# A change to a kernel

A Trainium2 kernel in raw Bass. Each change is traced through the code before it is run; then its result is given, and at the end why.

## The inputs

From the reference program:

~~~python
kernel_name = 'mk_flamingo_gated_d2_seqx_r4_a7a548'
~~~

The reference program's inputs, by name, type and shape:

~~~text
x: float32 [16, 256, 256]
ctx_1024: float32 [16, 256, 256]
g_xattn: float32 [2]
g_ffn: float32 [2]
L0_xattn_igate_w: float32 [8, 768]
L0_xattn_igate_b: float32 [8]
L0_xattn_fgate_w: float32 [8, 768]
L0_xattn_fgate_b: float32 [8]
L0_xattn_ln_scale: float32 [256]
L0_ffn_W_fc: float32 [1024, 256]
L0_ffn_b_fc: float32 [1024]
L0_ffn_A_fc: float32 [16, 256]
L0_ffn_B_fc: float32 [1024, 16]
L0_ffn_W_proj: float32 [256, 1024]
L0_ffn_b_proj: float32 [256]
L0_ffn_A_proj: float32 [16, 1024]
L0_ffn_B_proj: float32 [256, 16]
L1_xattn_Wq: float32 [256, 256]
L1_xattn_Wkv: float32 [256, 512]
L1_xattn_Wc: float32 [256, 256]
L1_ffn_router_w: float32 [256, 8]
L1_ffn_router_b: float32 [8]
L1_ffn_w1: float32 [8, 256, 512]
L1_ffn_b1: float32 [8, 512]
L1_ffn_w2: float32 [8, 512, 256]
L1_ffn_b2: float32 [8, 256]
L1_ffn_sw1: float32 [2, 256, 512]
L1_ffn_sb1: float32 [2, 512]
L1_ffn_sw2: float32 [2, 512, 256]
L1_ffn_sb2: float32 [2, 256]
~~~

## The kernel

This version passes the check below. Parts that the changes do not touch are left out, as marked.

~~~python
from contextlib import ExitStack
import numpy as np
import concourse.bass as bass
from concourse import mybir
from concourse.alu_op_type import AluOpType as ALU
F32 = mybir.dt.float32
F32R = mybir.dt.float32r
BF16 = mybir.dt.bfloat16
ACT = mybir.ActivationFunctionType
AX = mybir.AxisListType
RMAX = bass.bass_isa.ReduceOp.max
P = 128
LN_EPS = 1e-5
MLSTM_EPS = 1e-6
ROUND = 1.5 * 2.0 ** 23
QMAX = 127.0
# ... lines 17 to 37 left out
    def __init__(self, engine, semaphore, per, passed=None):
        self.engine, self.semaphore, self.per, self.passed = engine, semaphore, per, passed
# ... lines 40 to 49 left out
def pipeline(engine, count, order, parts, head=3):
    offsets = [offset for _, offset in order]
# ... lines 52 to 63 left out
class Mlstm:
    B, S, D, H = 16, 256, 256, 8
    DH = D // H
    J = S // P
    LO = 32
    HALF = P // 2
class FirstInputs:
    def __init__(self, nc, ctx, sem, ctx_in, ctx_t, ln_scale, ln_s, m_dram):
        S, D, H, J = Mlstm.S, Mlstm.D, Mlstm.H, Mlstm.J
# ... lines 73 to 81 left out
        self.masked, self.built = sem("masked"), sem("built")
# ... lines 83 to 88 left out
    def load_maxima(self, sync):
        for some, loaded in self.halves():
            sync.dma_start(self.mb[:, some, :], self.m_dram[0, some, :].partition_broadcast(P)).then_inc(loaded, 16)
# ... lines 92 to 94 left out
    def fill_values(self, pool):
        DH = Mlstm.DH
        for va in self.va:
            pool.memset(va[:], 0.0).then_inc(self.built, 1)
        pool.wait_ge(self.built, 2)
        for va in self.va:
            pool.memset(va[:, :, :, DH:DH + 1], 1.0).then_inc(self.built, 1)
            pool.memset(va[:, :, :, DH + 1:DH + 2], -1.0).then_inc(self.built, 1)
    def masks(self, pool):
        for some, loaded in self.halves():
            pool.wait_ge(loaded, 16)
            mb = self.mb[:, some, :]
            for out, src in ((mb[:, :, 0:P], mb[:, :, 0:P]), (self.mb_late[:, some, :], mb[:, :, P:Mlstm.S])):
                pool.affine_select(out=out, in_=src, compare_op=ALU.is_ge, fill=1e30, base=0,
                                   pattern=[[0, Mlstm.H // 2], [1, P]], channel_multiplier=-1).then_inc(self.masked, 1)
class LoraWeights:
    LATE = 2
    BANKS = 4
    def __init__(self, nc, ctx, w_fc_t, rank):
        self.ctx = ctx
        def sb(name, shape, dt=F32R):
            return ctx.enter_context(nc.sbuf_tensor("b_" + name, shape, dt))
# ... lines 117 to 141 left out
    def hold_banks(self, nc):
        self.banks = self.ctx.enter_context(nc.psum_tensor("b_banks", [P, self.BANKS, 512], F32))
    def quantise(self, dve, i, k, steps):
        raw = self.raw[i]
        after(dve, steps, k)
        if k == 0:
            ins = dve.tensor_scalar(raw, raw, self.inv[:, i:i + 1], ROUND, ALU.mult, ALU.add)
        elif k == 1:
            ins = dve.tensor_scalar(raw, raw, -ROUND, QMAX, ALU.add, ALU.min)
        else:
            ins = dve.tensor_scalar(self.kept[i], raw, -QMAX - 1.0, None, ALU.max)
        ins.then_inc(steps, 1)
# ... lines 154 to 178 left out
class GateRows:
    HALVES = 2
    LAST = 2
    def __init__(self, nc, ctx, sem, tok_all, ident, m_dram):
        B, S, H, J = Mlstm.B, Mlstm.S, Mlstm.H, Mlstm.J
        def sb(name, shape):
            return ctx.enter_context(nc.sbuf_tensor("ar_" + name, shape, F32))
# ... lines 186 to 196 left out
        self.m_kept = [sem(f"m_kept{k}") for k in range(self.HALVES)]
        self.tok_all, self.ident, self.m_dram = tok_all, ident, m_dram
    def part(self, tile, k):
        return tile[self.N * k:self.N * (k + 1), :]
    def place(self, queue, n, source, placed):
        H, S, LO = Mlstm.H, Mlstm.S, Mlstm.LO
        for at, dst in ((0, self.f), (LO, self.gate_i)):
            for b in range(2):
                row = H * (2 * n + b)
                at_b = Mlstm.HALF * b + at
# ... lines 207 to 223 left out
    def scans(self, dve, k):
# ... lines 225 to 231 left out
        step(dve.tensor_tensor_scan(cs, log_f, self.part(self.zero, k), 0.0, ALU.add, ALU.add))
# ... lines 233 to 237 left out
    def thresholds(self, act, k):
        act.wait_ge(self.max_done, k + 1)
        act.activation(self.part(self.thr, k), self.part(self.small, k), ACT.Exp).then_inc(self.thr_done, 1)
    def turn(self, pe, i, k, out):
        corner = self.ident[self.N * k:self.N * (k + 1), self.N * k:self.N * (k + 1)]
        rows, done = ((self.a, self.a_done), (self.thr, self.thr_done))[i]
        pe.wait_ge(done, k + 1)
        for j in range(Mlstm.J):
            mm = pe.transpose(out[:, j, :], self.part(rows, k)[:, j * P:(j + 1) * P], corner)
        mm.then_inc(self.turned[i], 1)
    def keep_turned(self, dve, i, k, out):
        dve.wait_ge(self.turned[i], k + 1)
        kept = self.tok_all[:, i, :, self.N * k:self.N * (k + 1)]
        if i == 0:
            dve.tensor_copy(kept, out).then_inc(self.tok_done[i], 1)
        else:
            dve.tensor_scalar(kept, out, MLSTM_EPS, None, ALU.add).then_inc(self.tok_done[i], 1)
    def keep_maxima(self, sync, k):
        b = Mlstm.B // self.HALVES
        sync.wait_ge(self.m_done, k + 1)
        sync.dma_start(self.m_dram[b * k:b * (k + 1)].rearrange("b h s -> (b h) s"), self.part(self.m, k)).then_inc(self.m_kept[k], 16)
def phase_mlstm(nc, x_all, tanh_g, ident, half_neg, passed, kept, src, lora, ctx_in, ctx_t, gate_w, gate_b, ln_scale):
    B, S, H, J = Mlstm.B, Mlstm.S, Mlstm.H, Mlstm.J
    with ExitStack() as ctx:
# ... lines 262 to 265 left out
        first = FirstInputs(nc, ctx, sem, ctx_in, ctx_t, ln_scale, lora.ln_s, m_dram)
        rows = GateRows(nc, ctx, sem, tok_all, ident, m_dram)
        lora.hold_zt(nc, kept)
        mlstm_gates(nc, src, x_all, tanh_g, ident, half_neg, ctx_t, gate_w, gate_b, qt_all, rows, lora, first)
        lora.hold_banks(nc)
        mlstm_heads(nc, sem, x_all, tanh_g, ident, half_neg, ctx_in, ctx_t, qt_all, m_dram, tok_all, rows, lora, first)
def mlstm_gates(nc, src, x_all, tanh_g, ident, half_neg, ctx_t, gate_w, gate_b, qt_all, rows, lora, first):
    B, S, D, H, J, LO, HALF = Mlstm.B, Mlstm.S, Mlstm.D, Mlstm.H, Mlstm.J, Mlstm.LO, Mlstm.HALF
# ... lines 274 to 279 stand in the diff
            return ctx.enter_context(nc.sbuf_tensor("ag_" + name, shape, dt))
        def bank(name, shape):
            return ctx.enter_context(nc.psum_tensor("ag_" + name, shape, F32))
        sem = cleared_semaphores(nc, ctx, "ag_")
        gate_raw = sb("gate_raw", [P, 4])
        wg_raw, wg = sb("wg_raw", [P, 6, 2 * H]), sb("wg", [P, 4, HALF])
        gb = sb("gb", [P, 1])
        kt = [sb(f"kt{u}", [P, 2, TOK]) for u in range(STEPS)]
# ... lines 288 to 290 left out
        g_rows = sb("g_rows", [P, (STEPS - 1) * S])
# ... lines 292 to 295 left out
        tz = [[bank(f"tz{u}_{c}", [P, TOK]) for c in range(2)] for u in range(2)]
        g_ps = [bank(f"g{u}", [P, S]) for u in range(2)]
        tok_ps = bank("tok", [P, J, rows.N])
        spare_ps = [bank("spare", [P, P]), tz[0][1]]
        thr_ps = tz[0][0][:, 0:J * rows.N].rearrange("p (j r) -> p j r", j=J)
        filled, tanh_loaded, tanh_done = sem("filled"), sem("tanh_loaded"), sem("tanh_done")
        wg_loaded, gb_loaded, built, ready = sem("wg_loaded"), sem("gb_loaded"), sem("built"), sem("ready")
        x_loaded, kt_loaded = [sem(f"x_loaded{n}") for n in range(STEPS)], [sem(f"kt_loaded{u}") for u in range(STEPS)]
# ... lines 304 to 311 left out
        z_done, tz_done, qt_done, gates_done, rows_done = sem("z_done"), sem("tz_done"), sem("qt_done"), sem("gates_done"), sem("rows_done")
        block = ctx.enter_context(nc.Block())
        xv = src.x.rearrange("b (j p) d -> p (b j) d", p=P)
        SCANNED, PLACED = STEPS // 2, STEPS - 1
# ... lines 316 to 320 left out
        def _(sync):
            def load_x(n):
                sync.dma_start(x_all[:, T * n:T * n + T, :], xv[:, T * n:T * n + T, :]).then_inc(x_loaded[n], 16)
            def load_kt(n):
                sync.dma_start(kt[n][:], ctx_t[:, :, n * TOK:(n + 1) * TOK]).then_inc(kt_loaded[n], 16)
            def place(n):
                sync.wait_ge(rows_done, n + 1)
                place_rows(sync, n)
# ... lines 329 to 338 stand in the diff
            for n in range(2, SCANNED):
                place(n)
            sync.dma_start(lora.raw[1], src.w_pr_t).then_inc(w_loaded[1], 16)
            sync.dma_start(down_raw[:], src.lora_down).then_inc(down_loaded, 16)
# ... lines 343 to 355 stand in the diff
        @block.gpsimd
        def _(pool):
            pool.memset(gb[:], 0.0).then_inc(built, 1)
            pool.memset(wg[:], 0.0).then_inc(built, 1)
            pool.memset(half_neg[:], -0.5).then_inc(filled, 1)
            pool.memset(ident[:], 0.0).then_inc(filled, 1)
            pool.wait_ge(filled, 2)
            pool.affine_select(out=ident[:], in_=ident[:], compare_op=ALU.not_equal, fill=1.0, base=0,
# ... lines 364 to 366 left out
            def rstds(n):
                u = n % 2
                pool.wait_ge(mv_done, T * n + T)
                pool.tensor_scalar(rstd[u][:], mean_var[u][:, :, 1], LN_EPS, None, ALU.add).then_inc(var_eps, 1)
# ... lines 371 to 373 left out
            for n in range(STEPS):
                rstds(n)
            first.masks(pool)
            pool.wait_ge(built, 2)
# ... lines 378 to 380 left out
        def _(act):
            act.dma_start(gate_raw[:], src.gates.partition_broadcast(P)).then_inc(tanh_loaded, 16)
            gate_cols = gate_b.rearrange("(n a) -> n a", a=1)
            act.wait_ge(built, 1)
            for b in range(2):
                for at, g in ((0, H), (LO, 0)):
                    act.dma_start(gb[HALF * b + at:HALF * b + at + H, :], gate_cols[g:g + H, :]).then_inc(gb_loaded, 16)
# ... lines 388 to 390 left out
            def turn(n):
                for c in range(2):
                    act.wait_ge(tz_done, 2 * n + c + 1)
                    act.activation(qt_all[:, c, n * TOK:(n + 1) * TOK], tz[n % 2][c][:], ACT.Copy).then_inc(qt_done, 1)
# ... lines 395 to 397 left out
            act.wait_ge(gb_loaded, 64)
            for n in range(STEPS):
                if n == 6:
# ... lines 401 to 409 stand in the diff
            steps = [0]
            def chained(ins):
                steps[0] += 1
                ins.then_inc(prep, 1)
# ... lines 414 to 461 left out
            def scale_by_tanh():
                dve.wait_ge(tanh_done, 1)
                chained(dve.tensor_scalar(scale[:, 1:2], scale[:, 1:2], tanh_g[:, 2:3], None, ALU.mult))
# ... lines 465 to 479 stand in the diff
                    rows.sizes(dve, 0)
            rows.scans(dve, 0)
            largest(0)
# ... lines 483 to 492 stand in the diff
            dve.wait_ge(down_lo_done, lora.KD + 1)
            dve.wait_ge(up_padded, 1)
            dve.wait_ge(b2_scaled, 1)
        @block.tensor
        def _(pe):
            def turn(n):
                u = n % 2
                pe.wait_ge(z_done, T * n + T)
                after(pe, qt_done, 2 * (n - 1))
                for c in range(2):
                    for t in range(T):
                        mm = pe.transpose(tz[u][c][:, t * P:(t + 1) * P], z[u][:, t, c * P:(c + 1) * P], ident[:])
                    mm.then_inc(tz_done, 1)
            def turn_amax(i):
                pe.wait_ge(amax_wide_done, i + 1)
                pe.transpose(spare_ps[i][:, 0:P], amax_wide[:, i, :], ident[:]).then_inc(amax_turned, 1)
            def context_part(n):
                pe.wait_ge(kt_loaded[n], 16)
                after(pe, rows_done, n - 1)
                for c in range(2):
                    for b in range(2):
                        pe.matmul(g_ps[n % 2][HALF * b:HALF * (b + 1), :], wg[:, 2 + c, :], kt[n][:, c, b * S:(b + 1) * S],
                                  start=(c == 0), stop=False)
            def query_part(n):
                pe.wait_ge(qt_done, 2 * (n + 1))
                for c in range(2):
                    for b in range(2):
                        mm = pe.matmul(g_ps[n % 2][HALF * b:HALF * (b + 1), :], wg[:, c, :], qt_all[:, c, (2 * n + b) * S:(2 * n + b + 1) * S],
# ... lines 521 to 523 left out
            pe.wait_ge(ready, 1)
            for n in range(STEPS):
                context_part(n)
                if n >= 1:
                    query_part(n - 1)
                turn(n)
# ... lines 530 to 537 stand in the diff
    W = S + P
# ... lines 539 to 545 stand in the diff
    MR = 3
    LOW = lora.BANKS - 1
    PAIR = 2
    GROUPS = H * SLOT // P
    GH = H // GROUPS
    with ExitStack() as ctx:
        def sb(name, shape, dt=F32):
            return ctx.enter_context(nc.sbuf_tensor("a_" + name, shape, dt))
# ... lines 554 to 561 left out
        ot = [sb(f"ot{i}", [P, GROUPS, S]) for i in range(R)]
# ... lines 563 to 571 left out
        hp = ctx.enter_context(nc.psum_tensor("a_hp", [P, J, 512], F32))
        hvt = [ctx.enter_context(nc.psum_tensor(f"a_hvt{i}", [P, 512], F32)) for i in range(2)]
        hv = hp[:].rearrange("p j (h d) -> p j h d", d=SLOT)
        tok_ps = hvt[0][:, S:2 * S].rearrange("p (k j r) -> p k j r", k=2, j=J)
        ready = sem("ready")
# ... lines 577 to 582 left out
        ot_done, turned = sem("ot_done"), sem("turned")
# ... lines 584 to 592 left out
        block = ctx.enter_context(nc.Block())
        cv = ctx_in.rearrange("b (j p) d -> b p j d", p=P)
        @block.sync
        def _(sync):
# ... lines 597 to 603 stand in the diff
                sync.dma_start(mb[n % MR][:], m_dram[n].partition_broadcast(P)).then_inc(m_loaded[n % MR], 16)
                after(sync, qk_done, (n - 1) * H)
                sync.dma_start(kt[u][:], ctx_t[:, :, n * S:(n + 1) * S]).then_inc(kt_loaded[u], 16)
                after(sync, va_done, n - 1)
                sync.dma_start(c_raw[u][:], cv[n]).then_inc(c_loaded[u], 16)
        @block.gpsimd
        def _(pool):
            def masks(n):
                u = n % MR
                pool.wait_ge(m_loaded[u], 16 * (n // MR + 1))
                for out, src in ((mb[u][:, :, 0:P], mb[u][:, :, 0:P]), (mb_late[u][:], mb[u][:, :, P:S])):
                    pool.affine_select(out=out, in_=src, compare_op=ALU.is_ge, fill=1e30, base=0,
                                       pattern=[[0, H], [1, P]], channel_multiplier=-1).then_inc(masked, 1)
# ... lines 617 to 621 left out
            def h_rstds(n):
                pool.wait_ge(hz_done, J * n + J)
                pool.tensor_scalar(h_rstd[:], h_mv[:, :, 1], LN_EPS, None, ALU.add).then_inc(h_var_eps, 1)
                pool.wait_ge(h_var_eps, n + 1)
                pool.tensor_tensor(h_rstd[:], h_rstd[:], half_neg[:, 0:J], ALU.pow).then_inc(h_rstd_done, 1)
            def update_x(n):
                pool.wait_ge(h_rstd_done, n + 1)
                for j in range(J):
                    pool.tensor_tensor(hz[:, j, :], hz[:, j, :], h_rstd[:, j:j + 1].broadcast_to([P, D]), ALU.mult).then_inc(scaled, 1)
                for j in range(J):
                    pool.wait_ge(scaled, J * n + j + 1)
                    xs = x_all[:, J * n + j, :]
# ... lines 634 to 642 stand in the diff
                    h_rstds(n - 2)
                    update_x(n - 2)
                if n + 2 < B:
                    masks(n + 2)
                if n + 1 < B:
                    values(n + 1)
                if n == RSTD_AT:
                    pool.wait_ge(b_mv_done, BT)
                    pool.tensor_scalar(b_rstd[:], b_mv[:, :, 1], lora.wide[:, 0:1], lora.wide[:, 1:2], ALU.mult, ALU.add).then_inc(b_var_eps, 1)
# ... lines 652 to 655 left out
        def _(act):
            def keep_outputs(n, g):
# ... lines 658 to 660 left out
                act.activation(ot[u][:, g, :], hvt[g % 2][:, 0:S], ACT.Copy).then_inc(ot_done, 1)
# ... lines 662 to 668 left out
            for n in range(B):
# ... lines 670 to 686 left out
                if n == 1:
                    rows.thresholds(act, 1)
            for g in range(GROUPS):
                if g == GROUPS // 2:
# ... lines 691 to 700 left out
        def _(dve):
            post_step = Chain(dve, post, 3)
            dve.wait_ge(const_loaded, 16)
            dve.tensor_scalar(ln_s[:], ln_s[:], tanh_g[:, 0:1], None, ALU.mult).then_inc(ready, 1)
            def weigh(n, h):
                k = n * H + h
                dve.wait_ge(qk_done, k + PAIR)
                dve.wait_ge(decay_done, 2 * (k + PAIR))
                after(dve, cv_done, k + PAIR - CR)
                at, banks = slice(h, h + PAIR), slice(h % QUAD, h % QUAD + PAIR)
                dve.scalar_tensor_tensor(out=c_mat[:, at, :], in0=qk[:, banks, 0:W], scalar=SCALE, in1=decay[:, at, :],
                                         op0=ALU.mult, op1=ALU.mult).then_inc(c_done, PAIR)
            def normalise(n):
# ... lines 714 to 716 left out
                for i in range(2):
                    post_step(dve.scalar_tensor_tensor(out=nrm[:], in0=hv[:, :, :, DH + i], scalar=MLSTM_EPS,
                                                       in1=nrm[:] if i else thr, op0=ALU.add, op1=ALU.max))
# ... lines 720 to 746 left out
            def one_more(n, half):
                if STATS_AT <= n < STATS_AT + BT:
                    (ffn_aggregate if half else ffn_stat)(n - STATS_AT)
                if Z_AT <= n < Z_AT + BT and half:
# ... lines 751 to 757 stand in the diff
                    if h == 0:
                        rows.scans(dve, 1)
                    elif h < H - PAIR:
                        lora.quantise(dve, 1, h // PAIR, first.w_steps[1])
# ... lines 762 to 765 left out
            for n in range(B):
                for h in range(0, QUAD, PAIR):
                    weigh(n, h)
                    prepare(n, h)
                if n >= 2:
# ... lines 771 to 782 stand in the diff
            for c in range(lora.KD):
                dve.wait_ge(b_zt_hi_done, c + 1)
                dve.tensor_tensor(lora.zt_lo[:, c, :], qk[:, c, :], lora.zt_hi[:, c, :], ALU.subtract).then_inc(b_zt_lo_done, 1)
            normalise(B - 1)
# ... lines 787 to 795 left out
        def _(pe):
# ... lines 797 to 807 left out
            def values(n, g):
                u = n % R
                pe.wait_ge(c_done, n * H + GH * (g + 1))
                after(pe, ot_done, GROUPS * n + g - 1)
# ... lines 812 to 820 left out
            def turn_outputs(n):
                pe.wait_ge(ot_done, GROUPS * (n + 1))
                after(pe, hp_read, n)
                for g in range(GROUPS):
# ... lines 825 to 832 stand in the diff
                if n > 0:
# ... lines 834 to 844 stand in the diff
                    pe.wait_ge(first.built, 3 * R)
                pe.wait_ge(va_done, n + 1)
                for g in range(GROUPS // 2):
                    values(n, g)
            pe.wait_ge(b_z_done, BT)
            pe.wait_ge(c_done, (B - 1) * H + QUAD + PAIR)
            for c in range(lora.KD):
                for t in range(BT):
                    mm = pe.transpose(qk[:, c, t * P:(t + 1) * P], lora.z[:, t, c * P:(c + 1) * P], ident[:])
                mm.then_inc(b_zt_done, 1)
            for g in range(GROUPS // 2, GROUPS):
# ... lines 856 to 868 left out
class AttnInputs:
    J, S, D, H = 2, 256, 256, 16
    FIRST = 3
    HALF, PARTS = 64, 3
# ... lines 873 to 875 left out
    def __init__(self, nc, ctx, kept, t):
        def sb(name, shape, dt=F32):
            return ctx.enter_context(nc.sbuf_tensor("c_" + name, shape, dt, side="right"))
        J, S, D = self.J, self.S, self.D
# ... lines 880 to 900 left out
def phase_lora_ffn(nc, x_all, tanh_g, ident, half_neg, passed, lora, attn):
    D, FF, G, WIDE = lora.D, lora.FF, lora.G, lora.WIDE
    T = 4
    TOK = T * P
# ... lines 905 to 911 left out
    with ExitStack() as ctx:
        def sb(name, shape, dt=F32):
            return ctx.enter_context(nc.sbuf_tensor("b_" + name, shape, dt))
        def bank(name, shape):
            return ctx.enter_context(nc.psum_tensor("b_" + name, shape, F32))
# ... lines 917 to 953 left out
        S = attn.S
# ... lines 955 to 960 left out
        def _(sync):
# ... lines 962 to 977 left out
        def _(act):
# ... lines 979 to 1028 left out
        def _(pool):
            def rstds(n):
                alone(pool, mv_done, n * T + T, passed)
                pool.tensor_scalar(rstd[:], mean_var[:, :, 1], lora.wide[:, 0:1], lora.wide[:, 1:2], ALU.mult, ALU.add).then_inc(var_eps, 1)
                pool.wait_ge(var_eps, n + 1)
                pool.tensor_tensor(rstd[:], rstd[:], half_neg[:, 0:T], ALU.pow).then_inc(rstd_done, 1)
            def bias_x(n):
                pool.wait_ge(z_done, n * T + T)
                for t in range(T):
                    xs = x_all[:, n * T + t, :]
                    pool.tensor_tensor(xs, xs, b2[:], ALU.add).then_inc(x_biased, 1)
            def late_rstds():
                pool.wait_ge(h_mv_done, HT)
                pool.tensor_scalar(h_rstd[:], h_mv[:, :, 1], LN_EPS, None, ALU.add).then_inc(h_var_eps, 1)
                pool.wait_ge(h_var_eps, 1)
                pool.tensor_tensor(h_rstd[:], h_rstd[:], half_neg[:, 0:HT], ALU.pow).then_inc(h_rstd_done, 1)
            def late_update():
# ... lines 1046 to 1049 left out
                for t in range(HT):
                    pool.wait_ge(h_scaled, t + 1)
                    xs = x_all[:, CHUNKS * T - HT + t, :]
                    pool.tensor_tensor(xs, xs, lora.late_hn[:, t, :], ALU.add).then_inc(h_x_done, 1)
            pool.sem_inc(var_eps, 1)
# ... lines 1055 to 1062 stand in the diff
            late_update()
            pool.memset(attn.minus[:], -1.0).then_inc(minus_set, 1)
            pool.wait_ge(c_loaded[0], 16)
            pool.tensor_copy(attn.ct_hi[:], attn.c_raw[0][:]).then_inc(ct_hi_done, 1)
            pool.wait_ge(ct_hi_done, 1)
            pool.tensor_tensor(attn.ct_lo[:], attn.c_raw[0][:], attn.ct_hi[:], ALU.subtract).then_inc(ct_lo_done, 1)
            with pool.Fori(2, CHUNKS - 1) as n:
                rstds(n + 1)
                bias_x(n + 1)
            pool.wait_ge(a_mv_done, AT)
            pool.tensor_scalar(a_rstd[:], a_mv[:, :, 1], LN_EPS, None, ALU.add).then_inc(a_var_eps, 1)
# ... lines 1074 to 1078 left out
        def _(dve):
# ... lines 1080 to 1110 left out
            def add_x(n, t):
# ... lines 1112 to 1114 left out
                dve.scalar_tensor_tensor(out=xs, in0=y[t][:, 0:D], scalar=lora.scale[:, 1:2], in1=xs,
                                         op0=ALU.mult, op1=ALU.add).then_inc(x_added, 1)
# ... lines 1117 to 1217 left out
        def _(pe):
            def transpose_z(n, c):
# ... lines 1220 to 1223 left out
                for t in range(T):
                    mm = pe.transpose(turned[:, t * P:(t + 1) * P], z[:, t, c * P:(c + 1) * P], ident[:])
# ... lines 1226 to 1269 left out
            def first_rows():
                pe.wait_ge(a_z_done, attn.J)
                for c in range(KD):
                    for j in range(attn.J):
                        mm = pe.transpose(halves(turned)[:, c, j * P:(j + 1) * P], attn.z[:, j, c * P:(c + 1) * P], ident[:])
# ... lines 1275 to 1319 left out
            def turn_low2(n, some=range(T)):
                pe.wait_ge(low2_kept, n * T + some.stop)
                for t in some:
                    mm = pe.transpose(turned[:, t * P:(t + 1) * P], low2_rows[:, t, :], ident[:])
# ... lines 1324 to 1335 left out
class RoutedRows:
    TILES = 4
    EARLY = 3
    E, KD, FF = 8, 2, 512
    def __init__(self, nc, ctx, router_w, w1_in):
        def sb(name, shape, dt=F32R):
            return ctx.enter_context(nc.sbuf_tensor("d_" + name, shape, dt))
# ... lines 1343 to 1347 left out
        self.banks = [ctx.enter_context(nc.psum_tensor(f"d_bank{i}", [P, 512], F32)) for i in range(self.EARLY)]
# ... lines 1349 to 1351 left out
def phase_attention(nc, x_all, ident, half_neg, attn, routed):
    B, S, D, H = 16, 256, 256, 16
# ... lines 1354 to 1359 left out
    QUAD = P // OSLOT
# ... lines 1361 to 1368 left out
    with ExitStack() as ctx:
        def sb(name, shape, dt=F32):
            return ctx.enter_context(nc.sbuf_tensor("c_" + name, shape, dt))
# ... lines 1372 to 1386 left out
        def pb(name, shape):
            return ctx.enter_context(nc.psum_tensor("c_" + name, shape, F32))
# ... lines 1389 to 1402 left out
        built = sem("built")
# ... lines 1404 to 1417 left out
        t_done, exp_done, pv_done, ot_done = sem("t_done"), sem("exp_done"), sem("pv_done"), sem("ot_done")
# ... lines 1419 to 1428 left out
        def _(sync):
# ... lines 1430 to 1471 left out
        def _(pool):
# ... lines 1473 to 1478 left out
            def rstds(n):
                pool.wait_ge(mv_done, J * n + J)
                after(pool, z_done, J * n)
                pool.tensor_scalar(rstd[:], mean_var[:, :, 1], LN_EPS, None, ALU.add).then_inc(var_eps, 1)
# ... lines 1483 to 1486 left out
            for i in range(R):
                pool.memset(va[i][:], 1.0).then_inc(built, 1)
# ... lines 1489 to 1501 left out
            pool.tensor_scalar(d_rstd[:], d_mv[:, :, 1], LN_EPS, None, ALU.add).then_inc(d_var_eps, 1)
# ... lines 1503 to 1505 left out
        def _(act):
# ... lines 1507 to 1535 left out
            def keep_outputs(n, g):
                act.wait_ge(pv_done, n * H + QUAD * (g + 1))
                after(act, o_turned, 2 * (n - 1) + g // 2 + 1)
                act.activation(ot[:, g, :], o_ps[:, g % 2, :], ACT.Copy).then_inc(ot_done, 1)
# ... lines 1540 to 1549 left out
            act.wait_ge(built, R)
# ... lines 1551 to 1581 left out
        def _(dve):
# ... lines 1583 to 1628 left out
            def add_x(n):
                dve.wait_ge(out_done, n + 1)
                xs = x_all[:, J * n:J * n + J, :]
                dve.tensor_tensor(xs, xs, odd_bank(n)[:], ALU.add).then_inc(x_done, 1)
# ... lines 1633 to 1703 left out
        def _(pe):
            def transpose_z(n):
# ... lines 1706 to 1708 left out
                for c in range(2):
                    for j in range(J):
                        mm = pe.transpose(even_bank(n)[:, c, j * P:(j + 1) * P], rows(n)[:, j, c * P:(c + 1) * P], ident[:])
# ... lines 1712 to 1752 left out
            def turn_max(n):
# ... lines 1754 to 1757 left out
                for j in range(J):
                    mm = pe.transpose(even_bank(n)[0:2 * H, 0, j * P:(j + 1) * P],
                                      m_tok[:, j].rearrange("p k r h -> p (k r h)").bitcast(F32), ident[:])
# ... lines 1761 to 1775 left out
            def weigh_values(n, g):
                pe.wait_ge(exp_done, n * H + QUAD * (g + 1))
                after(pe, ot_done, QUADS * n + g - 1)
# ... lines 1779 to 1787 left out
            def turn_outputs(n, half):
                pe.wait_ge(ot_done, QUADS * n + 2 * half + 2)
# ... lines 1790 to 1795 left out
                for j in range(J):
                    for a in range(2):
                        mm = pe.transpose(even_bank(n)[:, j, a * P:(a + 1) * P], ot[:, 2 * half + a, j * P:(j + 1) * P], ident[:])
                mm.then_inc(o_turned, 1)
            def turn_y(n):
                pe.wait_ge(y_done, 2 * n + 2)
                for c in range(2):
                    for j in range(J):
                        mm = pe.transpose(even_bank(n)[:, c, j * P:(j + 1) * P], y[:, j, c * P:(c + 1) * P], ident[:])
# ... lines 1805 to 1815 left out
            def routed_turn(r):
# ... lines 1817 to 1821 left out
                for j in range(2):
                    for c in range(routed.KD):
                        mm = pe.transpose(d_zt_ps[r][:, c, j * P:(j + 1) * P], routed.z[:, 2 * r + j, c * P:(c + 1) * P], ident[:])
# ... lines 1825 to 1895 left out
def moe_sizes(x_all, router_w, w2_in):
    class S:
        D, E, NE, FF = 256, router_w.shape[2], w2_in.shape[0], w2_in.shape[2] * P
        TILES = x_all.shape[1]
        T = 2
        TOK = T * P
        CHUNKS = TILES // T
        KD, KF = D // P, FF // P
        TOP = 2
        ROWS = (TILES + T) * P
# ... lines 1906 to 1909 left out
def phase_moe(nc, x_all, tanh_g, ident, half_neg, passed, routed, router_w, router_b, w1_in, b1_in, w2_in, b2_in, out):
    S = moe_sizes(x_all, router_w, w2_in)
# ... lines 1912 to 1914 left out
    with ExitStack() as ctx:
        def sb(name, shape, dt=F32):
            return ctx.enter_context(nc.sbuf_tensor("d_" + name, shape, dt))
        sem = cleared_semaphores(nc, ctx, "d_")
        class M:
# ... lines 1920 to 1934 left out
            banks = routed.banks + [ctx.enter_context(nc.psum_tensor(f"d_bank{i}", [P, 512], F32)) for i in range(routed.EARLY, 8)]
            z_in_loaded = [sem(f"z_in_loaded{u}") for u in range(2)]
            e_loaded = [sem(f"e_loaded{u}") for u in range(2)]
        route = moe_route(nc, S, M, ctx, sem, x_all, tanh_g, ident, half_neg, routed, w1_in, router_b, b1_in, w2_in, z_rows, zt_kept)
        experts = moe_experts(nc, S, M, ctx, sem, route, ident, passed, w1_in, w2_in, b2_in, z_rows, y_rows, zt_kept)
# ... lines 1940 to 1942 left out
        def _(sync):
# ... lines 1944 to 1947 left out
        def _(pool):
# ... lines 1949 to 1952 left out
        def _(act):
# ... lines 1954 to 1957 left out
        def _(dve):
# ... lines 1959 to 1962 left out
        def _(pe):
# ... lines 1964 to 1966 left out
def moe_route(nc, S, M, ctx, sem_of, x_all, tanh_g, ident, half_neg, routed, w1_in, router_b, b1_in, w2_in, z_rows, zt_kept):
    E, NE, KD, KF, FF, D, T, TOK, TOP = S.E, S.NE, S.KD, S.KF, S.FF, S.D, S.T, S.TOK, S.TOP
    TILES, CHUNKS = S.TILES, S.CHUNKS
# ... lines 1970 to 1975 left out
    GT = 4 * T
    GROUPS = TILES // GT
# ... lines 1978 to 1981 left out
    def sb(name, shape, dt=F32):
        return ctx.enter_context(nc.sbuf_tensor("dr_" + name, shape, dt))
# ... lines 1984 to 2010 left out
    both = [sb(f"both{u}", [P, GT + 1, E], BF16) for u in range(2)]
# ... lines 2012 to 2024 left out
    with nc.sbuf_tensor("dr_z", [P, TILES - routed.TILES, D], F32) as z:
# ... lines 2026 to 2033 left out
    small_loaded, shared_loaded, ready = sem("small_loaded"), sem("shared_loaded"), sem("ready")
# ... lines 2035 to 2050 left out
    def on_sync(sync):
# ... lines 2052 to 2054 left out
        def load_expert(group):
            if group == 0:
                sync.wait_ge(ready, 3)
# ... lines 2058 to 2092 left out
        at = [sync.value_load(M.tiles_at[:, 1, u:u + 1], min_val=0, max_val=(E + 1) * S.ROWS - TOK) for u in range(2)]
# ... lines 2094 to 2096 left out
        for u in range(2):
            sync.dma_start(M.z_in[u][:], z_rows[bass.ds(at[u], TOK), :].rearrange("(t p) d -> p t d", p=P)).then_inc(M.z_in_loaded[u], 16)
        for u in range(ZR):
            sync.wait_ge(zt_stored[u], 32 * ((CHUNKS - 1 - u) // ZR + 1))
    def on_gpsimd(pool):
        def rstds(q):
            pool.wait_ge(mv_done, PT * (q + 1))
            pool.tensor_scalar(rstd[q % NR][:], mean_var[q % NR][:, :, 1], LN_EPS, None, ALU.add).then_inc(var_eps, 1)
            pool.wait_ge(var_eps, q + 1)
            pool.tensor_tensor(rstd[q % NR][:], rstd[q % NR][:], half_neg[:, 0:PT], ALU.pow).then_inc(rstd_done, 1)
        def scatter(i):
# ... lines 2108 to 2110 left out
            apart = 5 * place // 2 if group == GROUPS - 1 else place
            pool.wait_ge(gelu_hi, KF * (2 * group + 3) + apart)
            for k in range(TOP):
                at = TOP * i + k
                pool.indirect_dma_start(z_rows, bass.IndirectOffsetOnAxis(ap=pos_i[:, at:at + 1], axis=0), z_tile(i),
# ... lines 2116 to 2137 left out
    def on_scalar(act, turn_experts):
        def turn(r):
            act.wait_ge(zt_done, r + 1)
            after(act, zt_stored[r % ZR], 32 * (r // ZR))
            after(act, gates_done, r - ZR + 1)
            if ZR <= r < ZR + DIRECT:
                act.wait_ge(hid_done, KF * (r - ZR + 1))
            act.activation(zt_hi[r % ZR][:], zt_ps[r % 2][:], ACT.Copy).then_inc(zt_hi_done, 1)
# ... lines 2146 to 2173 left out
        for h in range(CHUNKS):
            for m in range(KF):
                if m % 2 == 0 and 2 * h + 2 + m // 2 < CHUNKS:
                    turn(2 * h + 2 + m // 2)
# ... lines 2178 to 2185 left out
        act.wait_ge(diff_done, GROUPS)
        act.activation(den[:], diff[:], ACT.Exp).then_inc(exp_done, 1)
        split(3)
    def on_vector(dve, turn_experts):
# ... lines 2190 to 2204 left out
        def turn(r):
            dve.wait_ge(zt_hi_done, r + 1)
            dve.tensor_tensor(zt_lo[r % ZR][:], zt_ps[r % 2][:], zt_hi[r % ZR][:], ALU.subtract).then_inc(zt_lo_done, 1)
# ... lines 2208 to 2211 left out
        def output(n):
            dve.wait_ge(y_done, n + 1)
            xs = x_all[:, T * n:T * (n + 1), :]
            dve.scalar_tensor_tensor(out=xs, in0=y_bank(n, n % 2), scalar=M.half_tanh[:, 0:1], in1=xs, op0=ALU.mult, op1=ALU.add).then_inc(x_added, 1)
        step, after_pick = Chain(dve, route, 6), Chain(dve, ranked, 4)
        def choose(g):
# ... lines 2218 to 2222 left out
            for t in range(GT):
                ins = dve.max(top[:, t, :], gates[:, t, :])
            step(ins)
            for t in range(GT):
                ins = dve.max_index(top_i[:, t, :], top[:, t, :], gates[:, t, :])
            step(ins)
        def mark(g):
# ... lines 2230 to 2235 left out
            dve.tensor_tensor(both[g % 2][:, 0:GT, :], pick[:, :, 0, :], pick[:, :, 1, :], ALU.add).then_inc(both_done, 1)
# ... lines 2237 to 2257 left out
        def mark_tiles():
            for e in range(E):
                ins = dve.tensor_scalar(past[:, e, :], tile_no[0:1, :], ends[0:1, e + 1:e + 2], None, ALU.is_ge)
# ... lines 2261 to 2287 left out
        def prepare_biases():
            dve.tensor_scalar(M.half_tanh[:], tanh_g[:, 3:4], 1.0 / (NE - E), None, ALU.mult).then_inc(ready, 1)
            dve.memset(zero1[:], 0.0).then_inc(ready, 1)
# ... lines 2291 to 2301 left out
        dve.tensor_tensor(w2_lo[:], w2_raw, w2_hi[:], ALU.subtract).then_inc(ready, 1)
# ... lines 2303 to 2345 left out
    def on_tensor(pe, turn_experts):
        def turn(r):
            pe.wait_ge(z_done, T * (r + 1))
            after(pe, zt_lo_done, r - 1)
            for t in range(T):
                for c in range(KD):
                    mm = pe.transpose(zt_ps[r % 2][:, c, t * P:(t + 1) * P], z_tile(T * r + t)[:, c * P:(c + 1) * P], ident[:])
            mm.then_inc(zt_done, 1)
# ... lines 2354 to 2389 left out
        def hidden_late(n, u):
            pe.wait_ge(zt_loaded[u], 8 * (n - u) + (16 - 16 * ((DIRECT + 1 - u) // 2)))
            for m in range(KF):
                if isinstance(n, int) and n == MID:
                    if m < HR:
                        pe.wait_ge(gelu_hi, MID * KF - (MID * KF - 1 - m) % HR)
                    else:
                        pe.wait_ge(pos_done, GROUPS - 1)
# ... lines 2398 to 2400 left out
        def output(n, u):
            pe.wait_ge(gelu_lo, KF * n + KF)
            if isinstance(n, int) and n <= MID:
                if n == 0:
                    pe.wait_ge(ready, 3)
                if n == MID:
                    pe.wait_ge(pos_done, GROUPS)
# ... lines 2408 to 2440 left out
        first = MID + 2
# ... lines 2442 to 2458 left out
def moe_experts(nc, S, M, ctx, sem_of, route, ident, passed, w1_in, w2_in, b2_in, z_rows, y_rows, zt_kept):
    E, KD, KF, FF, D, T, TOK = S.E, S.KD, S.KF, S.FF, S.D, S.T, S.TOK
# ... lines 2461 to 2464 left out
    def one(name, shape, dt=F32):
        return ctx.enter_context(nc.sbuf_tensor(f"de_{name}", shape, dt))
# ... lines 2467 to 2542 left out
    def on_gpsimd(pool):
# ... lines 2544 to 2558 left out
        def share_bias():
            shared = out_bias[:, E, :]
            pool.wait_ge(bias_loaded, 16)
            for e in range(E + 1, S.NE):
                pool.tensor_tensor(shared, shared, out_bias[:, e, :], ALU.add).then_inc(bias_shared, 1)
# ... lines 2564 to 2566 left out
            for e in range(E):
                pool.tensor_tensor(out_bias[:, e, :], out_bias[:, e, :], shared, ALU.add).then_inc(bias_shared, 1)
# ... lines 2569 to 2594 left out
    def on_vector(dve):
# ... lines 2596 to 2615 left out
        def second(i, u):
# ... lines 2617 to 2623 left out
            dve.tensor_tensor(ys[u][:], y_ps[u], out_bias[:, bass.ds(e, 1), :].broadcast_to([P, T, D]), ALU.add).then_inc(y_copied, 1)
# ... lines 2625 to 2668 left out
def moe_combine(nc, S, M, sem_of, route, experts, x_all, tanh_g, zt_kept, y_rows, out):
    E, NE, KD, KF, FF, D, T, TOK, TOP = S.E, S.NE, S.KD, S.KF, S.FF, S.D, S.T, S.TOK, S.TOP
# ... lines 2671 to 2679 left out
    rows = [M.w2_lo[:, u].bitcast(F32) for u in range(RR)]
# ... lines 2681 to 2727 left out
    def on_vector(dve):
# ... lines 2729 to 2743 left out
        def weigh(n):
            dve.wait_ge(gathered[n % RR], 16 * T * TOP * (n // RR + 1))
            for k in range(TOP):
                if k > 0:
                    dve.wait_ge(weighed, T * (TOP * n + k))
                for t in range(T):
                    xs = x_all[:, T * n + t, :]
                    dve.scalar_tensor_tensor(out=xs, in0=rows[n % RR][:, t * TOP + k, :], scalar=M.prob[:, T * n + t, k:k + 1], in1=xs,
                                             op0=ALU.mult, op1=ALU.add).then_inc(weighed, 1)
        def outputs(n):
# ... lines 2754 to 2756 left out
            dve.scalar_tensor_tensor(out=xs, in0=y[n % 2], scalar=M.half_tanh[:, 0:1], in1=xs, op0=ALU.mult,
                                     op1=ALU.add).then_inc(x_added, 1)
# ... lines 2759 to 2807 left out
def phase_store(nc, x_all, out):
    with ExitStack() as ctx:
# ... lines 2810 to 2813 left out
        def _(sync):
# ... lines 2815 to 2817 left out
def flamingo_kernel(nc, t, out, phases="ABCD"):
    with ExitStack() as ctx:
        x_all = ctx.enter_context(nc.sbuf_tensor("x_all", [P, 32, 256], F32))
        tanh_g = ctx.enter_context(nc.sbuf_tensor("tanh_g", [P, 4], F32))
        ident = ctx.enter_context(nc.sbuf_tensor("ident", [P, P], F32))
# ... lines 2823 to 2883 left out
~~~

## The check

Each version is built for the chip and then run in the instruction-level simulator with its race detector on. The run must end, and the outputs must be finite and agree with the reference within bounds. A version can fail by a data race, a semaphore race, a deadlock, NaN or inf, wrong values, a read of memory that it has not written, or a refusal by the build. The simulator fills memory that was never written with NaN and refuses most reads of bytes that still belong to an earlier tile.

## Change 1, to the kernel above

~~~diff
--- before.py
+++ after.py
@@ -274,6 +274,7 @@
     T = 2 * J
     TOK = T * P
     STEPS = B // 2
+    WARM = 2
     R, G = lora.R, lora.G
     with ExitStack() as ctx:
         def sb(name, shape, dt=F32):
@@ -329,10 +330,10 @@
             for some, loaded in ((slice(0, J), x_loaded[0]), (slice(J, T), x_loaded_late)):
                 sync.dma_start(x_all[:, some, :], xv[:, some, :]).then_inc(loaded, 16)
             sync.dma_start(wg_raw[:], gate_w).then_inc(wg_loaded, 16)
-            load_kt(0)
             for n in range(1, STEPS):
                 load_x(n)
-                load_kt(n)
+                load_kt(n - 1)
+            load_kt(STEPS - 1)
             for n in range(2):
                 place(n)
             sync.dma_start(lora.raw[0], src.w_fc_t).then_inc(w_loaded[0], 16)
@@ -343,13 +344,13 @@
             for raw, cols in zip(lora.up_raw, lora.up_kept):
                 sync.dma_start(raw, src.lora_up[:, cols]).then_inc(up_loaded, 16)
             place(SCANNED)
+            rows.keep_maxima(sync, 0)
             first.load_inputs(sync)
             sync.dma_start(lora.b2[:], src.b_pr.partition_broadcast(P)).then_inc(b2_loaded, 16)
+            sync.wait_ge(rows.m_kept[0], 16)
+            first.load_maxima(sync)
             for n in range(SCANNED + 1, PLACED):
                 place(n)
-            rows.keep_maxima(sync, 0)
-            sync.wait_ge(rows.m_kept[0], 16)
-            first.load_maxima(sync)
             for k in range(2):
                 sync.wait_ge(rows.placed[k], 64 * (SCANNED, PLACED - SCANNED)[k])
             sync.wait_ge(up_loaded, 32)
@@ -401,9 +402,9 @@
                     rows.logarithms(act, 0)
                 turn(n)
                 gates(n)
+            rows.thresholds(act, 0)
             act.wait_ge(rows_done, STEPS)
             rows.place_last(act)
-            rows.thresholds(act, 0)
             act.wait_ge(b_loaded, 16)
         @block.vector
         def _(dve):
@@ -465,15 +466,18 @@
                 dve.wait_ge(b2_loaded, 16)
                 dve.tensor_scalar(lora.b2[:], lora.b2[:], tanh_g[:, 2:3], None, ALU.mult).then_inc(b2_scaled, 1)
             dve.memset(lora.up[3 * G:, :].bitcast(F32), 0.0).then_inc(up_padded, 1)
-            dve.wait_ge(wg_loaded, 16)
-            dve.wait_ge(built, 2)
-            for at, g in ((0, H), (LO, 0)):
-                dve.tensor_copy(wg[:, 0:2, at:at + H], wg_raw[:, 0:2, g:g + H])
-                ins = dve.tensor_tensor(wg[:, 2:4, at:at + H], wg_raw[:, 2:4, g:g + H], wg_raw[:, 4:6, g:g + H], ALU.add)
-            ins.then_inc(ready, 1)
+            def gate_weights():
+                dve.wait_ge(wg_loaded, 16)
+                dve.wait_ge(built, 2)
+                for at, g in ((0, H), (LO, 0)):
+                    dve.tensor_copy(wg[:, 0:2, at:at + H], wg_raw[:, 0:2, g:g + H])
+                    ins = dve.tensor_tensor(wg[:, 2:4, at:at + H], wg_raw[:, 2:4, g:g + H], wg_raw[:, 4:6, g:g + H], ALU.add)
+                ins.then_inc(ready, 1)
             for i in range(STEPS + 1):
                 if i < STEPS:
                     stat(i)
+                if i == 0:
+                    gate_weights()
                 if i >= 1:
                     norm(i - 1)
                 if i == STEPS - 1:
@@ -483,10 +487,10 @@
             split_down()
             largest(1)
             rows.keep_turned(dve, 0, 0, tok_ps[:])
-            rows.keep_turned(dve, 1, 0, thr_ps)
             scales(0)
             scales(1)
             scale_by_tanh()
+            rows.keep_turned(dve, 1, 0, thr_ps)
             dve.wait_ge(rows.tok_done[0], 1)
             dve.wait_ge(rows.tok_done[1], 1)
             dve.wait_ge(inverted, 2)
@@ -530,8 +534,11 @@
             query_part(STEPS - 1)
             rows.turn(pe, 0, 0, tok_ps[:])
             turn_amax(0)
+            turn_amax(1)
             rows.turn(pe, 1, 0, thr_ps)
-            turn_amax(1)
+            pe.wait_ge(qt_done, 2 * STEPS)
+            for _ in range(WARM):
+                pe.matmul(tz[1][0][:], ident[:], x_all[:, 0:2, :].rearrange("p j d -> p (j d)"), start=True, stop=True)
 def mlstm_heads(nc, sem, x_all, tanh_g, ident, half_neg, ctx_in, ctx_t, qt_all, m_dram, tok_all, rows, lora, first):
     B, S, D, H, DH, J = Mlstm.B, Mlstm.S, Mlstm.D, Mlstm.H, Mlstm.DH, Mlstm.J
     SCALE = float(DH) ** -0.5
@@ -539,7 +546,6 @@
     R = 2
     QUAD = P // DH
     DR, CR = 8, 8
-    WARM = 2
     SLOT = 2 * DH
     BT = lora.z.shape[1]
     STATS_AT, RSTD_AT, Z_AT = 6, 10, 11
@@ -597,7 +603,7 @@
             for n in range(1, B):
                 u = n % R
                 after(sync, decay_done, 2 * (n + 1 - MR) * H)
-                if n == 3:
+                if n == 5:
                     rows.keep_maxima(sync, 1)
                 if n == B // 2:
                     sync.wait_ge(rows.m_kept[1], 16)
@@ -634,9 +640,9 @@
                     pool.tensor_tensor(xs, xs, hz[:, j, :], ALU.add).then_inc(x_done, 1)
             pool.wait_ge(first.built, 3 * R)
             values(0)
+            masks(1)
             for i in range(2):
                 lora.raise_hi(pool, i, up_hi_done)
-            masks(1)
             pool.wait_ge(ready, 1)
             for n in range(OWN + 2):
                 if n >= 2:
@@ -751,7 +757,7 @@
                     ffn_norm(n - Z_AT)
             def prepare(n, h):
                 if n == 0:
-                    if h == PAIR:
+                    if h == 2 * PAIR:
                         rows.sizes(dve, 1)
                     lora.quantise(dve, 0, min(h // PAIR, 2), first.w_steps[0]) if h < H - PAIR else lora.quantise(dve, 1, 0, first.w_steps[1])
                 if n == 1:
@@ -771,12 +777,12 @@
                     h_stat(n - 2)
                     h_norm(n - 2)
                 one_more(n, 0)
+                if n == 2:
+                    for i in (1, 0):
+                        rows.keep_turned(dve, i, 1, tok_ps[:, i])
                 for h in range(QUAD, H, PAIR):
                     weigh(n, h)
                     prepare(n, h)
-                if n == 2:
-                    for i in (1, 0):
-                        rows.keep_turned(dve, i, 1, tok_ps[:, i])
                 if n >= 1:
                     normalise(n - 1)
                 one_more(n, 1)
@@ -825,8 +831,6 @@
                     for j in range(J):
                         mm = pe.transpose(hp[:, j, g * P:(g + 1) * P], ot[n % R][:, g, j * P:(j + 1) * P], ident[:])
                 mm.then_inc(turned, 1)
-            for _ in range(WARM):
-                pe.matmul(hp[:, 0, :], ident[:], x_all[:, 0:2, :].rearrange("p j d -> p (j d)"), start=True, stop=True)
             for n in range(B):
                 pe.wait_ge(kt_loaded[n % R], 16 * (n // R + 1))
                 scores(n, 0)
@@ -834,11 +838,13 @@
                     for g in range(GROUPS // 2, GROUPS):
                         values(n - 1, g)
                 scores(n, 1)
+                if n == 2:
+                    pe.wait_ge(ot_done, GROUPS * (n - 1) + 3)
+                    for i in range(2):
+                        rows.turn(pe, i, 1, tok_ps[:, i])
                 if n > 0:
                     turn_outputs(n - 1)
                 if n == 2:
-                    for i in range(2):
-                        rows.turn(pe, i, 1, tok_ps[:, i])
                     for i in range(2):
                         pe.wait_ge(rows.tok_done[i], 2)
                 if n == 0:
@@ -1055,8 +1061,8 @@
             pool.sem_inc(rstd_done, 1)
             pool.memset(low2_rows[:], 0.0).then_inc(padded, 1)
             rstds(1)
+            bias_x(1)
             bias_x(0)
-            bias_x(1)
             rstds(2)
             late_rstds()
             bias_x(2)
~~~

### Trace

1. Hunks, in order.
 - Gates: `WARM = 2` is added.
 - Gates sync: `load_kt(n - 1)` now follows `load_x(n)` (kt tiles, `kt_loaded`).
 - Gates sync: `keep_maxima(sync, 0)` and `load_maxima` move ahead of places 5 and 6 (`m_done`, `m_kept[0]`, `m_dram`).
 - Gates ACT: `thresholds(act, 0)` goes before `place_last`.
 - Gates DVE: `gate_weights()` is called after `stat(0)`; `keep_turned(dve, 1, 0, thr_ps)` goes after the scales.
 - Gates PE: `turn_amax(1)` precedes the thr turn; warm matmuls write `tz[1][0]`.
 - Heads: WARM is removed; `keep_maxima(sync, 1)` moves to n == 5; `masks(1)` precedes `raise_hi`; `sizes(dve, 1)` moves to h == 4; `keep_turned` and `rows.turn` for half 1 move earlier, with a new wait on `ot_done`.
 - LoRA Pool: `bias_x(1)` now precedes `bias_x(0)` (`x_all`, `z_done`, `x_biased`).

2. kt loads. There are STEPS = 8 tiles and 8 semaphores. The loop n = 1..7 loads kt 0..6 and the tail loads 7, so each is loaded once. `context_part(n)` waits `kt_loaded[n]` at 16. Closed.

3. Can the early `keep_maxima(sync, 0)` close a cycle? It waits `m_done` >= 1, from `rows.scans(dve, 0)` after the DVE loop. SCANNED = 4, so half 0 is steps 0..3, and places 0..4 are issued earlier on sync. `place(4)` waits `rows_done` 5. The `b2_loaded` wait sits in the function called after the scans, so b2 being loaded after the maxima harms nothing. `load_maxima` reads `m_dram[0]` after `m_kept[0]` reaches 16. Places 5 and 6 write partitions of half 1, which scans 0 does not touch. No cycle appears.

4. ACT: `thresholds` waits `max_done` >= 1, again from scans 0, which uses half 0 only. `place_last` then runs later and belongs to half 1. The final sync waits cover 64·4 and 64·3 increments of the sync places, not the ACT one. No printed DVE work before scans 0 needs `place_last`.

5. `gate_weights()`: `ready` is waited on by PE before its first matmul. `stat(0)` needs x only, `wg_loaded` comes from sync and `built` from Pool's memsets. None depends on PE. Closed by `pe.wait_ge(ready, 1)`.

6. PE tail in gates. `turn_amax(1)` writes `tz[0][1]`, last read by ACT at step 6. `query_part(7)` waits `qt_done` 16, so that read is over. DVE's order is now turned tok, scales 0, scales 1, tanh, thr. PE gives tok, amax 0, amax 1, thr, the same order, and thr stays in `tz[0][0]`, untouched by scales. The warm output is [128, 512] fp32, one 2 KiB bank, and `tz[1][0]` was last read at step 7, covered by `pe.wait_ge(qt_done, 2 * STEPS)`. Its operands `ident` and `x_all[:, 0:2, :]` were ordered through `z_done`. The matmuls carry no increment, but the Trainium skill's TensorE page states that matmuls complete in program order, so later PE increments in the heads cover them. Legal and ordered.

7. Removing the heads' warm writes: did anything need `hp` filled? They wrote bank 0 of `hp` only. GROUPS = 8·64/128 = 4, so `turn_outputs` writes 4·128 = 512 columns in both banks before a read. Nothing is lost.

8. Half 1 turns at n = 2. `tok_ps` is `hvt[0]` columns 256..511, the same bank that ACT reads for g = 0 and 2. The wait is `ot_done` >= 4·1+3 = 7, which includes output (1, 2), the last `hvt[0]` read. Output (1, 3) uses `hvt[1]`. The Trainium skill's PSUM page makes a same-bank overlap an error even at disjoint columns; this wait prevents it. DVE reaches `keep_turned` after `weigh(2, 0)` and `weigh(2, 2)`, so `c_done` is 20, enough to free four qk banks for `scores(2, 1)`. It takes i = 1 first, so both turns are over before the first read. PE's `tok_done` wait of 2 then holds back values(2, 0). No cycle.

9. `masks(1)` waits `m_loaded[1]` 16. The sync load for n = 1 needs a non-positive `decay_done` count. `keep_maxima(1)` at n = 5 precedes the `m_kept[1]` wait at n = 8. Both close.

10. `sizes(dve, 1)` at h = 4 comes after `weigh(0, 4)`, which waits `decay_done` 2·6 = 12, and before scans 1 at n = 1. Would ACT stall on half 1's logarithms before giving head 5's decay? That call is among the left-out ACT lines. It remains unsettled, without evidence of a fault.

11. LoRA Pool: before, the order was `rstds(1)`, `bias_x(0)`, `bias_x(1)`, `rstds(2)`. Now chunk 1 is biased first. Each call does four in-place adds on `x_all[:, n * T + t, :]`, each with `.then_inc(x_biased, 1)`. The semaphore is a single running count, not one per chunk. Under the old order, counts 1..4 meant tiles 0..3. Under the new order, counts 1..4 mean tiles 4..7, and tiles 0..3 are done only at counts 5..8.

12. Who reads the count? `add_x(n, t)` on DVE rewrites the same x tile: `out=xs, ... in1=xs`. Its waits are in left-out lines 1112 to 1114. The loop form `bias_x(n + 1)` suggests a running wait such as n·T + t + 1. With that, `add_x(0, 0)` passes at count 1, after tile 4 is biased, while Pool's add on tile 0 may still be to come. Pool reads and writes tile 0, DVE reads and writes tile 0, and nothing printed orders them.

13. Does another path order them? `rstds(2)` follows `bias_x(0)` on Pool, so a DVE wait on `rstd_done` for chunk 2 before `add_x(0, t)` would imply it. That DVE order is left out. If chunk 2's normalising follows chunk 0's adds, no such path exists. As for a deadlock, `bias_x(1)` waits `z_done` 8, and normalising chunk 1 precedes the old `bias_x(1)` as well; a stall arises only if it comes after `add_x(0)`. The semaphore itself has one incrementing engine, in a fixed order.

14. Weighing. Gates and heads close in the trace, except the logarithms of half 1. The swap of `bias_x` breaks the running count's meaning for chunks 0 and 1, and the consumer updates the same tiles in place. The forecast is an unordered pair on `x_all` between Pool's bias and DVE's add in the LoRA phase. The unseen waits of `add_x`, and a possible ordering through `rstd_done`, leave room for a pass.

Verdict before the run: it fails with a data race (chance of passing: 36 in 100).

### Result

The version passed the check. It also gave the right result on a Trainium2 chip.

## Why change 1 passed

A near version failed with a data race:

~~~text
PsumBankConflict: PSUM bank conflict (core 0): PE WRITE(a_hvt0) and the earlier Activation READ(a_hvt0) both use PSUM bank 6, partitions 0-31, and nothing orders them: the earlier instruction is Activation instruction #94 and engine PE is only synchronized with Activation instructions through #87.
Prior Instruction I-1183 : ACT Activation wait:S[a_cv_done]>=14 out=[dt.float32@a_ot1_set+512:[[1024, 128], [1, 256]]] in=[dt.float32@a_hvt0_set:[[512, 128], [1, 256]], 0, 1, 0] func=ActivationFunctionType.Copy  update:S[a_ot_done]++1
[cut]
~~~

From that version to this one:

~~~diff
--- before.py
+++ after.py
@@ -840,4 +840,5 @@
                 scores(n, 1)
                 if n == 2:
+                    pe.wait_ge(ot_done, GROUPS * (n - 1) + 3)
                     for i in range(2):
                         rows.turn(pe, i, 1, tok_ps[:, i])
~~~

The riskiest edit moves the two `rows.turn(pe, i, 1, tok_ps[:, i])` calls ahead of `turn_outputs(n - 1)`. `tok_ps` is `hvt[0][:, S:2 * S]`, columns 256 to 511 of the bank whose columns 0 to 255 `keep_outputs` copies out as `hvt[g % 2][:, 0:S]`.

The message's read writes `a_ot1` at +512, which with S = 256 is group 2 of an odd item: output (1, 2), completion 7 of `ot_done`. PE's earlier waits stop short. `values(1, 3)` waits only for GROUPS·1 + 3 − 1 = 6, and `values(2, g)` comes later. So nothing ordered the turn after that read, as the message says: Activation #94 against sync through #87.

In the kernel before the change, the turns stood after `turn_outputs(1)`, whose `pe.wait_ge(ot_done, GROUPS * (n + 1))` demands 8. The added `pe.wait_ge(ot_done, GROUPS * (n - 1) + 3)` demands 7, exactly the missing completion. Output (1, 3) uses `hvt[1]` and need not be waited for. No cycle arises: `values(1, 2)` is issued on PE before the wait.

The rule is the Trainium skill's PSUM page: two engines in one bank and quadrant collide even at disjoint columns. The message agrees, naming bank 6 and partitions 0-31.

The trace in hindsight. Step 12 went wrong. It wrote "With that, `add_x(0, 0)` passes at count 1", having supplied a threshold of n·T + t + 1 itself, and step 14 ranked this above the places closed on printed lines. What the page prints is only that `bias_x(1)` and `bias_x(0)` run next to each other on Pool, each add bumping `x_biased`, and that `add_x` updates x in place. No printed line shows `add_x` meeting a count between 1 and 7. Step 13 even named a possible ordering, through `rstds(2)` and `rstd_done`, and did not let it lower the suspicion enough. The run reported no race there; which wait orders the pair is not shown.

Step 8 was right and was the decisive one. Recounted: 4·1 + 3 = 7 and `c_done` 16 + 4 = 20 both hold. Step 10's question about "head 5's decay" was well placed: `sizes` now stands behind `decay_done` 12, which needs the decay of heads 0 to 5, so an ACT wait for `sizes` ahead of head 5's decay would have closed a cycle with DVE. The run ended, so no such cycle exists; the ACT lines that show why are left out.

To carry over. When a PSUM write is moved ahead of a call that waits, recount which completion of the other engine's reads of that bank the remaining waits reach, disjoint columns included. A race built on a wait value that is not printed deserves little weight against risks that printed waits close.
